# Start-up order of the attention blocks and of the experts block: constant loads, memsets, first weight splits and the semaphores that gate them

A Trainium2 kernel in raw Bass, reviewed for correctness before it was run.

## The reference

~~~python
import numpy as np
import jax
import jax.numpy as jnp
def _softmax(x, axis=-1):
    return jax.nn.softmax(x, axis=axis)
def _gelu(x):
    return jax.nn.gelu(x, approximate=True)
def _silu(x):
    return jax.nn.silu(x)
def _sigmoid(x):
    return jax.nn.sigmoid(x)
def _layernorm(x, axis=-1, eps=1e-05):
    m = jnp.mean(x, axis=axis, keepdims=True)
    v = jnp.var(x, axis=axis, keepdims=True)
    return (x - m) / jnp.sqrt(v + eps)
def _scatter_add(tgt, idx, src, axis=0):
    return tgt.at[idx].add(src)
def _segment_sum(src, seg, n):
    return jax.ops.segment_sum(src, seg, n)
kernel_name = 'mk_decoder_postln_d1_seqx_r4_041e54'
def setup_inputs(seed: int=0):
    np.random.seed(seed)
    _w = jnp.asarray
    def _rec_inputs():
        import jax
        import jax.numpy as jnp
        _rk = jax.random.key(seed)
        x = 7.22e-05 + 1 * jax.random.normal(jax.random.fold_in(_rk, 1), (64, 128, 256), jnp.float32)
        _lenS = 128 - jax.random.randint(jax.random.fold_in(_rk, 7), (64,), 0, max(1, 128 // 4) + 1, jnp.int32)
        _lenS2 = 128 - jax.random.randint(jax.random.fold_in(_rk, 8), (64,), 0, max(1, 128 // 4) + 1, jnp.int32)
        _ctx_1024P = jax.random.normal(jax.random.fold_in(_rk, 11), (64, 16, 256), jnp.float32)
        _ctx_1024c = jax.random.dirichlet(jax.random.fold_in(_rk, 511), 0.3 * jnp.ones((16,), jnp.float32), (64, 128))
        _ctx_1024t = jnp.einsum('bsk,bkd->bsd', _ctx_1024c, _ctx_1024P)
        _ctx_1024t = _ctx_1024t * jax.lax.rsqrt(jnp.mean(jnp.square(_ctx_1024t)) + 1e-12) * 0.953939
        ctx_1024 = 4.13588e-05 + 0.999923 * (_ctx_1024t + 0.3 * jax.random.normal(jax.random.fold_in(_rk, 611), (64, 128, 256), jnp.float32))
        return (x, ctx_1024)
    x, ctx_1024 = _rec_inputs()
    def _L0_attn_setup():
        import jax, jax.numpy as jnp
        import numpy as np
        NUM_HEADS = 16
        N_EMBD = 256
        def alibi_bias(num_heads: int, seq_len: int) -> jnp.ndarray:
            pos = jnp.arange(seq_len, dtype=jnp.float32)
            dgrid = pos[None, :] - pos[:, None]
            slopes = 2.0 ** (-8.0 / num_heads * (jnp.arange(num_heads, dtype=jnp.float32) + 1.0))
            bias = slopes[:, None, None] * dgrid[None, :, :]
            return jnp.where(dgrid[None, :, :] > 0, -jnp.inf, bias)
        key = jax.random.key(seed)
        k1, k2, k3 = jax.random.split(key, 3)
        B, L, E = (2, 512, N_EMBD)
        x = jax.random.normal(k1, (B, L, E), dtype=jnp.float32)
        w_in = jax.random.normal(k2, (3 * E, E), dtype=jnp.float32) * 0.02
        w_out = jax.random.normal(k3, (E, E), dtype=jnp.float32) * 0.02
        return {'x': x, 'w_in': w_in, 'w_out': w_out}
    _L0_attn_all = _L0_attn_setup()
    _L0_attn_in = {k: v for k, v in _L0_attn_all.items() if k in ('w_in', 'w_out')}
    del _L0_attn_all
    def _L0_xattn_setup():
        import jax, jax.numpy as jnp
        import numpy as np
        B, S, D, H = (4, 512, 256, 16)
        DK = D // H
        def _split_heads(x):
            b, s, _ = x.shape
            return x.reshape(b, s, H, DK).transpose(0, 2, 1, 3)
        key = jax.random.key(seed)
        ks = jax.random.split(key, 8)
        scale = 1.0 / np.sqrt(D)
        return {'q': jax.random.normal(ks[0], (B, S, D), jnp.float32), 'k': jax.random.normal(ks[1], (B, S, D), jnp.float32), 'v': jax.random.normal(ks[2], (B, S, D), jnp.float32), 'Wq': jax.random.normal(ks[3], (D, D), jnp.float32) * scale, 'bq': jnp.zeros((D,), jnp.float32), 'Wk': jax.random.normal(ks[4], (D, D), jnp.float32) * scale, 'bk': jnp.zeros((D,), jnp.float32), 'Wv': jax.random.normal(ks[5], (D, D), jnp.float32) * scale, 'bv': jnp.zeros((D,), jnp.float32), 'Wo': jax.random.normal(ks[6], (D, D), jnp.float32) * scale, 'bo': jnp.zeros((D,), jnp.float32)}
    _L0_xattn_all = _L0_xattn_setup()
    _L0_xattn_in = {k: v for k, v in _L0_xattn_all.items() if k in ('Wq', 'bq', 'Wk', 'bk', 'Wv', 'bv', 'Wo', 'bo')}
    del _L0_xattn_all
    def _L0_ffn_setup():
        import jax, jax.numpy as jnp
        import numpy as np
        import math
        E = 8
        K = 2
        CF = 1.2
        D = 256
        H = 1024
        key = jax.random.key(seed)
        k0, k1, k2, k3 = jax.random.split(key, 4)
        B, T = (8, 512)
        x_btd = jax.random.normal(k0, (B, T, D), jnp.float32)
        Wr = jax.random.normal(k1, (D, E), jnp.float32) / np.sqrt(D)
        br = jnp.zeros((E,), jnp.float32)
        W1 = jax.random.normal(k2, (E, D, H), jnp.float32) / np.sqrt(D)
        b1 = jnp.zeros((E, H), jnp.float32)
        W2 = jax.random.normal(k3, (E, H, D), jnp.float32) / np.sqrt(H)
        b2 = jnp.zeros((E, D), jnp.float32)
        return dict(x_btd=x_btd, Wr=Wr, br=br, W1=W1, b1=b1, W2=W2, b2=b2)
    _L0_ffn_all = _L0_ffn_setup()
    _L0_ffn_in = {k: v for k, v in _L0_ffn_all.items() if k in ('Wr', 'br', 'W1', 'b1', 'W2', 'b2')}
    del _L0_ffn_all
    return {'x': x, 'ctx_1024': ctx_1024, 'L0_attn_w_in': _L0_attn_in['w_in'], 'L0_attn_w_out': _L0_attn_in['w_out'], 'L0_xattn_Wq': _L0_xattn_in['Wq'], 'L0_xattn_bq': _L0_xattn_in['bq'], 'L0_xattn_Wk': _L0_xattn_in['Wk'], 'L0_xattn_bk': _L0_xattn_in['bk'], 'L0_xattn_Wv': _L0_xattn_in['Wv'], 'L0_xattn_bv': _L0_xattn_in['bv'], 'L0_xattn_Wo': _L0_xattn_in['Wo'], 'L0_xattn_bo': _L0_xattn_in['bo'], 'L0_ffn_Wr': _L0_ffn_in['Wr'], 'L0_ffn_br': _L0_ffn_in['br'], 'L0_ffn_W1': _L0_ffn_in['W1'], 'L0_ffn_b1': _L0_ffn_in['b1'], 'L0_ffn_W2': _L0_ffn_in['W2'], 'L0_ffn_b2': _L0_ffn_in['b2']}
def reference(x, ctx_1024, L0_attn_w_in, L0_attn_w_out, L0_xattn_Wq, L0_xattn_bq, L0_xattn_Wk, L0_xattn_bk, L0_xattn_Wv, L0_xattn_bv, L0_xattn_Wo, L0_xattn_bo, L0_ffn_Wr, L0_ffn_br, L0_ffn_W1, L0_ffn_b1, L0_ffn_W2, L0_ffn_b2):
    import jax
    import jax.numpy as jnp
    def _L0_attn_ref(x, w_in, w_out):
        import jax, jax.numpy as jnp
        import numpy as np
        NUM_HEADS = 16
        N_EMBD = 256
        def alibi_bias(num_heads: int, seq_len: int) -> jnp.ndarray:
            pos = jnp.arange(seq_len, dtype=jnp.float32)
            dgrid = pos[None, :] - pos[:, None]
            slopes = 2.0 ** (-8.0 / num_heads * (jnp.arange(num_heads, dtype=jnp.float32) + 1.0))
            bias = slopes[:, None, None] * dgrid[None, :, :]
            return jnp.where(dgrid[None, :, :] > 0, -jnp.inf, bias)
        B, L, E = x.shape
        H = NUM_HEADS
        D = E // H
        qkv = jnp.einsum('ble,fe->blf', x, w_in)
        q, k, v = jnp.split(qkv, 3, axis=-1)
        def to_heads(t):
            return t.reshape(B, L, H, D).transpose(0, 2, 1, 3)
        q, k, v = (to_heads(q), to_heads(k), to_heads(v))
        scale = 1.0 / jnp.sqrt(jnp.asarray(D, dtype=x.dtype))
        scores = jnp.einsum('bhqd,bhkd->bhqk', q, k) * scale
        scores = scores + alibi_bias(H, L)[None]
        attn = jax.nn.softmax(scores, axis=-1)
        ctx = jnp.einsum('bhqk,bhkd->bhqd', attn, v)
        ctx = ctx.transpose(0, 2, 1, 3).reshape(B, L, E)
        return jnp.einsum('ble,fe->blf', ctx, w_out)
    def _L0_xattn_ref(q, k, v, Wq, bq, Wk, bk, Wv, bv, Wo, bo):
        import jax, jax.numpy as jnp
        import numpy as np
        B, S, D, H = (4, 512, 256, 16)
        DK = D // H
        def _split_heads(x):
            b, s, _ = x.shape
            return x.reshape(b, s, H, DK).transpose(0, 2, 1, 3)
        Q = _split_heads(q @ Wq + bq)
        K = _split_heads(k @ Wk + bk)
        V = _split_heads(v @ Wv + bv)
        scores = jnp.einsum('bhqd,bhkd->bhqk', Q, K)
        weights = jax.nn.softmax(scores, axis=-1)
        x = jnp.einsum('bhqk,bhkd->bhqd', weights, V)
        x = x.transpose(0, 2, 1, 3).reshape(q.shape[0], -1, D)
        return x @ Wo + bo
    def _L0_ffn_ref(x_btd, Wr, br, W1, b1, W2, b2):
        import jax, jax.numpy as jnp
        import numpy as np
        import math
        E = 8
        K = 2
        CF = 1.2
        D = 256
        H = 1024
        B, T, Dm = x_btd.shape
        N = B * T
        x = x_btd.reshape(N, Dm)
        cap = int(math.ceil(CF * N / E))
        probs = jax.nn.softmax(x @ Wr + br, axis=-1)
        gates, ids = jax.lax.top_k(probs, K)
        flat_ids = ids.reshape(-1)
        flat_g = gates.reshape(-1)
        M = N * K
        order = jnp.lexsort((-flat_g, flat_ids))
        s_ids = flat_ids[order]
        s_tok = (order // K).astype(jnp.int32)
        s_g = flat_g[order]
        counts = jnp.bincount(flat_ids, length=E)
        starts = jnp.concatenate([jnp.zeros((1,), counts.dtype), jnp.cumsum(counts)[:-1]])
        rank = jnp.arange(M) - starts[s_ids]
        valid = rank < cap
        pos = jnp.where(valid, s_ids * cap + rank, E * cap)
        disp_tok = jnp.zeros((E * cap + 1,), jnp.int32).at[pos].set(s_tok)[:E * cap]
        disp_g = jnp.zeros((E * cap + 1,), x.dtype).at[pos].set(s_g)[:E * cap]
        xg = x[disp_tok].reshape(E, cap, Dm)
        h = jax.nn.silu(jnp.einsum('ecd,edh->ech', xg, W1) + b1[:, None, :])
        out = jnp.einsum('ech,ehd->ecd', h, W2) + b2[:, None, :]
        gated = out * disp_g.reshape(E, cap, 1)
        y = jnp.zeros((N, Dm), x.dtype).at[disp_tok].add(gated.reshape(E * cap, Dm))
        return y.reshape(B, T, Dm)
    x = _layernorm(x + _L0_attn_ref(x, L0_attn_w_in, L0_attn_w_out), axis=-1)
    x = _layernorm(x + _L0_xattn_ref(x, ctx_1024, ctx_1024, L0_xattn_Wq, L0_xattn_bq, L0_xattn_Wk, L0_xattn_bk, L0_xattn_Wv, L0_xattn_bv, L0_xattn_Wo, L0_xattn_bo), axis=-1)
    x = _layernorm(x + _L0_ffn_ref(x, L0_ffn_Wr, L0_ffn_br, L0_ffn_W1, L0_ffn_b1, L0_ffn_W2, L0_ffn_b2), axis=-1)
    return x
_drawn_inputs = setup_inputs
def setup_inputs(seed=0):
    import zlib
    import numpy as np
    out = dict(_drawn_inputs(seed))
    spreads = {'L0_xattn_bq': (0.0, 0.1),
     'L0_xattn_bk': (0.0, 0.8),
     'L0_xattn_bv': (0.0, 0.1),
     'L0_xattn_bo': (0.0, 0.1),
     'L0_ffn_br': (0.0, 0.1),
     'L0_ffn_b1': (0.0, 0.317),
     'L0_ffn_b2': (0.0, 0.1)}
    factors = {}
    for name, (base, spread) in spreads.items():
        noise = np.random.default_rng([zlib.crc32(name.encode()), seed]).standard_normal(out[name].shape)
        drawn = base * np.exp(spread * noise) if base else spread * noise
        out[name] = jnp.asarray(drawn.astype(out[name].dtype))
    for name, factor in factors.items():
        out[name] = (out[name] * factor).astype(out[name].dtype)
    return out
~~~

## The kernel before

This version passed the check below.

Parts that the change does not touch are left out, as marked.

~~~python
import concourse.bass as bass
from concourse import mybir
from contextlib import ExitStack
FP32 = mybir.dt.float32
BF16 = mybir.dt.bfloat16
FP32R = mybir.dt.float32r
ALU = mybir.AluOpType
ACT = mybir.ActivationFunctionType
AX = mybir.AxisListType.X
P = 128
D = 256
H = 16
DK = D // H
NB = 4
G = NB * P
HALVES = D // P
HEADS_HALF = H // HALVES
QUADS = H // 4
PAIRS = H // 2
PAIR = 2 * DK
VW = 32
RING = 4
EPS = 1e-5
def wait(eng, sem, value):
    if not isinstance(value, int) or value > 0:
        eng.wait_ge(sem, value)
def wait_apart(engine, scratch, *waits):
    for sem, value in waits:
        engine.wait_ge(sem, value)
    tile, turn = scratch
    turn[0] = turn[0] % (tile.shape[1] - 1) + 1
    engine.tensor_tensor(tile[:, turn[0]:turn[0] + 1], tile[:, 0:1], tile[:, 0:1], ALU.add)
def matmul3(nc, out, left, right, start, stop, pick_l, pick_r):
    for n, (a, b) in enumerate(((0, 0), (0, 1), (1, 0))):
        last = nc.tensor.matmul(out, pick_l(left, a), pick_r(right, b), start=(start and n == 0), stop=(stop and n == 2))
    return last
def attention_block(nc, causal, groups, x_in, ctx_in, x_outs, qk_dram, w, consts):
    kv_own = ctx_in is not None
    n_tr = HALVES * (2 if kv_own else 1)
    n_proj = n_tr + 2 * HALVES
# ... lines 41 to 43 left out
    with ExitStack() as c:
        def sb(name, shape, dt=FP32):
            return c.enter_context(nc.sbuf_tensor(tag + name, shape, dt))
        def sem(name):
            return c.enter_context(nc.semaphore(tag + name))
# ... lines 49 to 75 left out
        rstd = sb("rstd", [P, NB])
        minus_half = sb("minus_half", [P, NB])
        scratch_v = (sb("scratch_v", [P, 9]), [0])
        scratch_p = (sb("scratch_p", [P, 65]), [0])
        if causal:
            bias_tab = sb("bias_tab", [P, H, P], BF16)
        if kv_own:
            bq = sb("bq", [P, HALVES])
            bk = sb("bk", [P, HALVES])
            bv = sb("bv", [P, D])
            bo = sb("bo", [P, D])
        A = [c.enter_context(nc.psum_tensor(f"{tag}A{i}", [P, G], FP32)) for i in range(RING)]
        B = [c.enter_context(nc.psum_tensor(f"{tag}B{i}", [P, G], FP32)) for i in range(2)]
        C = [c.enter_context(nc.psum_tensor(f"{tag}C{i}", [P, G], FP32)) for i in range(2)]
        const_in = sem("const_in")
        sel_in = sem("sel_in")
        table_in = sem("table_in")
        const_ready = sem("const_ready")
        x_loaded = [sem(f"x_loaded{i}") for i in range(2)]
        c_loaded = [sem(f"c_loaded{i}") for i in range(2)]
        y_stored = [sem(f"y_stored{i}") for i in range(2)]
        a_full = sem("a_full")
        b_full = sem("b_full")
        b_done = sem("b_done")
        lo_done = sem("lo_done")
        c_full = sem("c_full")
        c_done = sem("c_done")
        max_done = sem("max_done")
        m2_ready = sem("m2_ready")
        exp_done = sem("exp_done")
        sel_done = sem("sel_done")
        cleared = sem("cleared")
        q_stored = sem("q_stored")
        k_stored = sem("k_stored")
# ... lines 110 to 166 left out
                for par in range(2):
                    body(it * 2 + par, par)
            body(groups - 2, 0)
            body(groups - 1, 1)
        def par_of(fn, g, par, *a):
            gg = g if isinstance(g, int) else 4 + par
            return fn(gg, *a) % 2
        @block.sync
        def _(sp):
            n = 0
            for i, name in enumerate(("wq", "wk", "wv", "wo")):
                sp.dma_start(y_stage[:, i], w[name].rearrange("(t p) n -> p t n", p=P)).then_inc(const_in, 16)
                n += 16
            sp.dma_start(ident[:], consts["ident"]).then_inc(const_in, 16)
            n += 16
            if kv_own:
                sp.dma_start(bq[:], w["bq"].rearrange("(t p) -> p t", p=P), allow_slow_non_contiguous=True).then_inc(const_in, 16)
                sp.dma_start(bk[:], w["bk"].rearrange("(t p) -> p t", p=P), allow_slow_non_contiguous=True).then_inc(const_in, 16)
                sp.dma_start(bv[:], w["bv"].rearrange("(a n) -> a n", a=1).to_broadcast([P, D])).then_inc(const_in, 16)
                sp.dma_start(bo[:], w["bo"].rearrange("(a n) -> a n", a=1).to_broadcast([P, D])).then_inc(const_in, 16)
                n += 64
            def load(g, par):
                rows = bass.ds(g * G, G)
                sp.dma_start(x[:, par], x_in[rows, :].rearrange("(b p) n -> p b n", p=P)).then_inc(x_loaded[par], 16)
                if kv_own:
                    sp.dma_start(ctx[:, par], ctx_in[rows, :].rearrange("(b p) n -> p b n", p=P)).then_inc(c_loaded[par], 16)
            load(0, 0)
            load(1, 1)
            sp.dma_start(pr[:, 0], consts["sel_causal" if causal else "sel"]).then_inc(sel_in, 16)
            if causal:
                sp.dma_start(pr[:, 1], consts["bias_tab"]).then_inc(table_in, 16)
                sp.dma_start(on_stage, consts["coarse_mask"]).then_inc(table_in, 16)
            def store_qk(g, par):
                for i, stored in enumerate((q_stored, k_stored)):
                    wait(sp, lo_done, lo_p(g, n_tr + i * HALVES + 1) + 1)
                    sp.dma_start(qk_dram[par, i].rearrange("a t p n -> p (a t) n"),
                                 qk[:, i].rearrange("p a t n -> p (a t) n").bitcast(FP32)).then_inc(stored, 16)
            BLOCKS = tuple(enumerate(((0, 0), (0, 1), (1, 0))))
            def load_q(par, half):
                heads = half * HEADS_HALF
                for block, (part, _) in BLOCKS:
                    for a in range(2):
                        row = block * PAIR + a * DK
                        src = qk_dram[par, 0, part, half].rearrange("(j a d) n -> a d j n", a=2, d=DK)[a]
                        sp.dma_start(qq[row:row + DK, heads + a:heads + HEADS_HALF:2, :].bitcast(FP32), src).then_inc(qk_loaded[half], 16)
            def load_k(par, half):
                pairs = slice(half * PAIRS // HALVES, (half + 1) * PAIRS // HALVES)
                for block, (_, part) in BLOCKS:
                    src = qk_dram[par, 1, part, half].rearrange("(j r) n -> r j n", r=PAIR)
                    sp.dma_start(kk[block * PAIR:(block + 1) * PAIR, pairs, :].bitcast(FP32), src).then_inc(qk_loaded[half], 16)
            sp.wait_ge(cleared, 2)
            store_qk(0, 0)
            sp.wait_ge(q_stored, 16)
# ... lines 220 to 240 left out
                    load_q(1 - par, 1)
                    load_k(1 - par, 1)
                if not is_first(g):
                    store(g - 1, 1 - par)
                if isinstance(g, int) and g == groups - 1:
                    store(g, par)
            steps(sp, 0, step)
            for i in range(2):
                sp.wait_ge(y_stored[i], 16 * len(x_outs) * (groups // 2))
        CONST_N = 16 * (5 + (4 if kv_own else 0))
        @block.tensor
        def _(pe):
            pe.wait_ge(const_in, CONST_N)
            pe.wait_ge(const_ready, 1)
            def c_begin(idx):
                wait(pe, c_done, idx - 1)
            def after_projection(g, i):
                pe.wait_ge(lo_done, lo_p(g, i) + 1)
            def transposes(g, par, src, loaded, first):
                pe.wait_ge(loaded[par], (g - par) * 8 + 16)
                for half in range(HALVES):
                    i = first + half
                    if i < HALVES and isinstance(g, int) and g == 1:
# ... lines 264 to 348 left out
            def weigh(g, par, quad):
# ... lines 350 to 353 left out
                else:
                    after_projection(g + 1, n_proj - 2 + quad)
                wait(pe, sel_done if causal else exp_done, g * H + 4 * quad + 4)
                if quad == 0:
                    wait(pe, c_done, c_v(g, 1) + 1)
# ... lines 359 to 373 left out
            def output_back(g, par):
                for half in range(HALVES):
# ... lines 376 to 382 left out
                    for n in range(NB):
                        last = nc.tensor.matmul(b[:, n * P:(n + 1) * P], on[:, n, half * P:(half + 1) * P], ident[:],
                                                start=True, stop=True, is_transpose=True)
                    last.then_inc(b_full, 1)
            def output(g, par):
                pe.wait_ge(lo_done, lo_o(g, 1) + 1)
                for i in range(2):
                    c_begin(c_out(g, i))
                    b = C[par_of(c_out, g, par, i)]
                    for j in range(2):
                        n = 2 * i + j
                        for t in range(HALVES):
                            last = matmul3(nc, b[:, j * D:(j + 1) * D], oT, wo, t == 0, t == HALVES - 1,
                                           lambda o_, a, t=t, n=n: o_[:, a, t, n * P:(n + 1) * P],
                                           lambda w_, a, t=t: w_[:, a, t, :])
                    last.then_inc(c_full, 1)
            transposes(0, 0, x, x_loaded, 0)
            if kv_own:
                transposes(0, 0, ctx, c_loaded, HALVES)
            of_q, of_k = (0, (xT, wq)), (1, (cT, wk))
            project_qk(0, 0, (of_q, of_k))
            project_v(0, 0)
            score_max(0, 0, range(0, H // 2))
            def step(g, par):
                more = not is_last(g)
                if more:
                    transposes(g + 1, 1 - par, x, x_loaded, 0)
                score_max(g, par, range(8, 10))
                if not is_first(g):
                    output_back(g - 1, 1 - par)
                score_max(g, par, range(10, 13))
                if not is_first(g):
                    output(g - 1, 1 - par)
                score_max(g, par, range(13, 14))
                if more and kv_own:
                    transposes(g + 1, 1 - par, ctx, c_loaded, HALVES)
                score_max(g, par, range(14, H))
# ... lines 420 to 448 left out
        def _(act):
            act.wait_ge(const_in, CONST_N)
            def copy_in(g, par, banks):
                for i in banks:
# ... lines 453 to 470 left out
            def exps(g, par, quad):
# ... lines 472 to 475 left out
                for n in range(NB):
                    turn = 4 * quad + n
                    act.wait_ge(a_full, g * 2 * H + H + turn + 1)
                    nc.scalar.activation(pr[:, quad % 2, n, :], A[turn % RING][:, :], ACT.Exp).then_inc(exp_done, 1)
            def copy_quad(g, par, quad):
                act.wait_ge(b_full, b_oq(g, quad) + 1)
# ... lines 482 to 511 left out
        @block.vector
        def _(dve):
            chain = {"n": 0, "base": 0}
            def link(ins):
                chain["n"] += 1
                ins.then_inc(dve_chain, 1)
                dve.wait_ge(dve_chain, chain["base"] + chain["n"])
            if not causal:
                nc.vector.memset(mT[:, :], 0.0)
            nc.vector.memset(kk[3 * PAIR:P, :, :].bitcast(FP32), 0.0).then_inc(cleared, 1)
            link(nc.vector.memset(v[:, :, :, :], 0.0))
            nc.vector.memset(v[:, :, :, DK:DK + 1], 1.0)
            nc.vector.memset(minus_half[:, :], -0.5)
            nc.vector.memset(scratch_v[0][:, :], 0.0)
            nc.vector.memset(scratch_p[0][:, :], 0.0)
            dve.wait_ge(const_in, CONST_N)
            nc.vector.tensor_copy(ident_b[:], ident[:])
            dve.wait_ge(sel_in, 16)
            if causal:
                dve.wait_ge(table_in, 32)
                nc.vector.tensor_copy(mT[:, :], on_stage)
                nc.vector.tensor_copy(bias_tab[:].rearrange("p h k -> p (h k)"),
                                      pr[:, 1].rearrange("p a b -> p (a b)"))
            nc.vector.tensor_copy(sel[:].rearrange("p h k -> p (h k)"),
                                  pr[:, 0].rearrange("p a b -> p (a b)"))
            for i, wt in enumerate((wq, wk, wv, wo)):
                ins = nc.vector.tensor_copy(wt[:, 0], y_stage[:, i])
            link(ins)
            for i, wt in enumerate((wq, wk, wv, wo)):
                ins = nc.vector.tensor_tensor(wt[:, 1], y_stage[:, i], wt[:, 0].bitcast(FP32), ALU.subtract)
            ins.then_inc(const_ready, 1)
            START = chain["n"]
            def rest(g, par, i):
                idx = b_p(g, i)
# ... lines 546 to 594 left out
            def take_max(g, par):
                dve.wait_ge(c_full, c_m(g) + 1)
                b = C[par_of(c_m, g, par)]
                nc.vector.tensor_copy(mT[0:2 * H, :], b[0:2 * H, :].bitcast(BF16)[:, 0:G]).then_inc(c_done, 1)
            def normalise_quad(g, par, quad):
                dve.wait_ge(c_full, c_quad(g, quad) + 1)
# ... lines 601 to 632 left out
            def layernorm_apply(g, par):
                dve.wait_ge(stats_done, g + 1)
                dve.wait_ge(rstd_done, g + 1)
                for n in range(NB):
                    ins = nc.vector.tensor_scalar(y[:, par, n, :], y[:, par, n, :], mv[:, n, 0:1], rstd[:, n:n + 1],
                                                  ALU.subtract, ALU.mult)
                ins.then_inc(y_ready, 1)
            for i in range(n_proj):
                rest(0, 0, i)
            take_v(0, 0)
            maxes(0, 0, range(0, H // 2))
            def step(g, par):
                first = isinstance(g, int) and g == 0
                last = isinstance(g, int) and g == groups - 1
                links = 1 + QUADS + 1
                chain["base"], chain["n"] = START + g * links - (0 if first else 1), 0
                if not last:
                    for i in range(HALVES):
                        rest(g + 1, 1 - par, i)
# ... lines 652 to 685 left out
                if last:
                    for half in range(HALVES):
                        rest_o(g, par, half)
                    residual(g, par)
                    layernorm_stats(g, par)
                    layernorm_apply(g, par)
            steps(dve, 0, step)
        @block.gpsimd
        def _(pool):
            nc.gpsimd.memset(qq[:, :, :].bitcast(FP32), 0.0).then_inc(cleared, 1)
            pool.wait_ge(const_in, CONST_N)
            pool.wait_ge(const_ready, 1)
            def clear_future(g, par, heads):
                for h in heads:
                    wait_apart(nc.gpsimd, scratch_p, (exp_done, g * H + h + 1))
                    t = pr[:, (h // 4) % 2, h % 4, :].rearrange("p (n k) -> p n k", n=NB)
                    nc.gpsimd.affine_select(out=t, in_=t, compare_op=ALU.is_ge, fill=0.0, base=0,
                                            pattern=[[0, NB], [1, P]], channel_multiplier=-1).then_inc(sel_done, 1)
            def keep_residual(g, par):
                waits = [(x_loaded[par], (g - par) * 8 + 16)]
                if not (isinstance(g, int) and g < 2):
                    waits.append((c_done, c_out(g - 2, 1) + 1))
                wait_apart(nc.gpsimd, scratch_p, *waits)
                if kv_own:
                    ins = nc.gpsimd.tensor_tensor(xr[:, par], x[:, par], bo[:, :].unsqueeze(1).to_broadcast([P, NB, D]), ALU.add)
                else:
                    ins = nc.gpsimd.tensor_copy(xr[:, par], x[:, par])
                ins.then_inc(xr_ready, 1)
            def inverse_deviation(g, chained):
                waits = [(stats_done, g + 1)]
                if not (isinstance(g, int) and g == 0):
                    waits.append((y_ready, g))
                wait_apart(nc.gpsimd, scratch_p, *waits)
                nc.gpsimd.tensor_scalar(rstd[:, :], mv[:, :, 1], EPS, None, ALU.add).then_inc(pool_chain, 1)
                pool.wait_ge(pool_chain, g + 1)
                nc.gpsimd.tensor_tensor(rstd[:, :], rstd[:, :], minus_half[:, :], ALU.pow).then_inc(rstd_done, 1)
            keep_residual(0, 0)
            def step(g, par):
                last = isinstance(g, int) and g == groups - 1
                if not last:
                    keep_residual(g + 1, 1 - par)
                if causal:
                    clear_future(g, par, range(0, 4))
                if not (isinstance(g, int) and g == 0):
                    inverse_deviation(g - 1, 0)
                if causal:
                    clear_future(g, par, range(4, H))
                if last:
                    inverse_deviation(g, 0)
            steps(pool, 0, step)
I32 = mybir.dt.int32
E = 8
HID = 1024
HT = HID // P
BITS = 30
BITS_TURN = 5
def logits_block(nc, tiles, rows_dram, sum_dram, wr_dram, br_dram, ident_dram, logits):
    groups = tiles // NB
    LOADS = 4
    with ExitStack() as c:
        ident = c.enter_context(nc.sbuf_tensor("lg_ident", [P, P], FP32))
        wr = c.enter_context(nc.sbuf_tensor("lg_wr", [P, HALVES, E], FP32))
        br = c.enter_context(nc.sbuf_tensor("lg_br", [E, 1], FP32))
        zero = c.enter_context(nc.sbuf_tensor("lg_zero", [P, D + E], FP32))
        x2 = c.enter_context(nc.sbuf_tensor("lg_x2", [P, LOADS, NB, D], FP32))
        xT = c.enter_context(nc.sbuf_tensor("lg_xT", [P, 2, HALVES, G], FP32))
        lT = c.enter_context(nc.sbuf_tensor("lg_lT", [E, 2, G], FP32))
        tb = [c.enter_context(nc.psum_tensor(f"lg_T{i}", [P, G], FP32)) for i in range(4)]
        lb = [c.enter_context(nc.psum_tensor(f"lg_L{i}", [E, G], FP32)) for i in range(2)]
        bb = [c.enter_context(nc.psum_tensor(f"lg_B{i}", [P, NB, E], FP32)) for i in range(2)]
        const_in = c.enter_context(nc.semaphore("lg_const_in"))
        x_loaded = [c.enter_context(nc.semaphore(f"lg_x_loaded{i}")) for i in range(LOADS)]
        zero_made = c.enter_context(nc.semaphore("lg_zero_made"))
        zeroed = c.enter_context(nc.semaphore("lg_zeroed"))
        t_full = c.enter_context(nc.semaphore("lg_t_full"))
        a_copied = c.enter_context(nc.semaphore("lg_a_copied"))
        d_copied = c.enter_context(nc.semaphore("lg_d_copied"))
        l_full = c.enter_context(nc.semaphore("lg_l_full"))
        l_done = c.enter_context(nc.semaphore("lg_l_done"))
        b_full = c.enter_context(nc.semaphore("lg_b_full"))
        b_done = c.enter_context(nc.semaphore("lg_b_done"))
        block = c.enter_context(nc.Block())
        @block.sync
        def _(sp):
            sp.dma_start(ident[:], ident_dram).then_inc(const_in, 16)
            sp.dma_start(wr[:], wr_dram.rearrange("(t p) n -> p t n", p=P)).then_inc(const_in, 16)
            sp.dma_start(br[:], br_dram.rearrange("(p a) -> p a", a=1)).then_inc(const_in, 16)
            for g in range(groups):
                if g >= LOADS:
# ... lines 775 to 782 left out
        def _(pe):
            pe.wait_ge(const_in, 48)
            def logits_of(g):
                pe.wait_ge(a_copied, g + 1)
# ... lines 787 to 834 left out
        def _(dve):
# ... lines 836 to 840 left out
            nc.vector.memset(zero[:], 0.0).then_inc(zero_made, 1)
            dve.wait_ge(const_in, 48)
            for g in range(groups):
                dve.wait_ge(t_full, g + 1)
# ... lines 845 to 850 left out
def route_block(nc, tiles, cap, logits, rows_dram, ids_dram, consts):
    LT = -(-cap // P)
    ROWS = E * LT
    dump = ROWS * P
    BATCH = 16
    Q = 2 * tiles
    CH = P // E
    F = tiles * P // CH
    TJ = F // P
    with ExitStack() as c:
        def sb(name, shape, dt=FP32):
            return c.enter_context(nc.sbuf_tensor("rt_" + name, shape, dt))
        def sem(name):
            return c.enter_context(nc.semaphore("rt_" + name))
# ... lines 865 to 912 left out
        bi = c.enter_context(nc.psum_tensor("rt_I", [P, 2, ROWS], FP32))
        bt = c.enter_context(nc.psum_tensor("rt_T", [P, G], FP32))
        bc = c.enter_context(nc.psum_tensor("rt_C", [P, 8], FP32))
# ... lines 916 to 926 left out
        def _(sp):
            for dst, name in ((ident, "ident"), (same, "same_expert"), (before, "before"), (ebase, "ebase"), (iota8, "iota8"),
                              (iota_row, "iota_row"), (lane, "lane"), (dummy, "dummy_row")):
                sp.dma_start(dst[:], consts[name]).then_inc(const_in, 16)
            sp.wait_ge(gates_made, 1)
            sp.dma_start(rows_dram[0:tiles * P, D:D + E].rearrange("(t p) e -> p t e", p=P), gate_rows[:]).then_inc(gates_stored, 16)
# ... lines 933 to 937 left out
        def _(act):
            act.wait_ge(routed, 1)
            nc.scalar.activation(pr[:, :, :], pr[:, :, :], ACT.Exp).then_inc(act_done, 1)
            for b in range(Q // BATCH):
                act.wait_ge(rows_hit, b + 1)
# ... lines 943 to 945 left out
        def _(pe):
            pe.wait_ge(const_in, 128)
            pe.wait_ge(routed, 2)
            for j in range(TJ):
# ... lines 950 to 952 left out
            with pe.Fori(0, BITS // BITS_TURN) as turn:
                for k in range(BITS_TURN):
                    pe.wait_ge(counted, turn * BITS_TURN + (k + 1))
                    nc.tensor.matmul(bc[:, 0:1], same[:], cnt[:], start=True, stop=True).then_inc(total, 1)
            pe.wait_ge(routed, 3)
            nc.tensor.matmul(bc[:, 2:4], before[:], tot[:], start=True, stop=True)
            nc.tensor.matmul(bc[:, 4:6], same[:], tot[:], start=True, stop=True).then_inc(pe_done, 1)
            pe.wait_ge(routed, 4)
            for j in range(TJ):
# ... lines 962 to 974 left out
        def _(dve):
# ... lines 976 to 986 left out
            link(v.tensor_reduce(col[:], logits[:], AX, ALU.max))
            v.tensor_tensor(pr[:], logits[:], wide(col[:]), ALU.subtract).then_inc(routed, 1)
            dve.wait_ge(act_done, 1)
            link(v.tensor_reduce(col2[:], pr[:], AX, ALU.add))
            link(v.reciprocal(col[:], col2[:]))
            link(v.tensor_tensor(pr[:], pr[:], wide(col[:]), ALU.mult))
            dve.wait_ge(const_in, 128)
            link(v.tensor_reduce(gates[:, 0, :], pr[:], AX, ALU.max))
            lower = iota8[:].unsqueeze(1).to_broadcast([P, tiles, E])
# ... lines 996 to 1075 left out
        @block.gpsimd
        def _(pool):
            pool.wait_ge(routed, 5)
            for b in range(Q // BATCH):
                pool.wait_ge(rows_hit, b + 1)
                qs = slice(b * BATCH, (b + 1) * BATCH)
                t0 = b * BATCH % tiles
# ... lines 1083 to 1085 left out
def experts_block(nc, cap, rows_dram, ids_dram, sum_dram, w, consts):
    LT = -(-cap // P)
    NC = 3
# ... lines 1089 to 1093 left out
    W = max(widths)
    UP = 4
    HR = 4
    assert LT % 2 == 0 and W <= G
    with ExitStack() as c:
        def sb(name, shape, dt=FP32):
            return c.enter_context(nc.sbuf_tensor("ex_" + name, shape, dt))
        def sem(name):
            return c.enter_context(nc.semaphore("ex_" + name))
# ... lines 1103 to 1121 left out
        T = [c.enter_context(nc.psum_tensor(f"ex_T{i}", [P, G], FP32)) for i in range(2)]
        U = [c.enter_context(nc.psum_tensor(f"ex_U{i}", [P, G], FP32)) for i in range(UP)]
        Dn = [c.enter_context(nc.psum_tensor(f"ex_D{i}", [P, D], FP32)) for i in range(2)]
# ... lines 1125 to 1173 left out
        def _(sp):
            sp.dma_start(ident[:], consts["ident"]).then_inc(ident_in, 16)
            def load_w(e):
                ix = bass.ds(e, 1)
# ... lines 1178 to 1181 left out
            def load_small(e, j):
                ix = bass.ds(e, 1)
                sp.dma_start(b1[:, j], w["b1"][ix].rearrange("a (t p) -> p (a t)", p=P),
                             allow_slow_non_contiguous=True).then_inc(small_in, 16)
                sp.dma_start(b2[:, j], w["b2"][ix].to_broadcast([P, D])).then_inc(small_in, 16)
                sp.dma_start(mask[:, j], consts["expert_mask"][ix].to_broadcast([P, E])).then_inc(small_in, 16)
            load_ids(0, 0)
            load_w(0)
# ... lines 1190 to 1205 left out
        def _(pe):
            pe.wait_ge(ident_in, 16)
            def transpose_x(e, j, ch):
                s = e * NC + ch
                pr = par(j, ch)
                pe.wait_ge(x_loaded[pr], gathered(e, j, ch))
                for half in range(HALVES):
                    wait(pe, x_lo, s * 2 + half - 1)
# ... lines 1214 to 1251 left out
        def _(act):
            def round_x(e, j, ch):
                s = e * NC + ch
                for half in range(HALVES):
                    act.wait_ge(t_full, s * 2 + half + 1)
                    if half == 0 and not first_steps(e, ch, 2):
                        act.wait_ge(u_full, (s - 1) * HT)
                    nc.scalar.copy(xT[:, par(j, ch), 0, half, :widths[ch]], T[half][:, 0:widths[ch]]).then_inc(x_hi, 1)
            def round_w(e, j, which):
                if which == 0:
                    act.wait_ge(w_in, 32 * (e + 1))
                    if not (isinstance(e, int) and e < 2):
                        act.wait_ge(d_full, LT * (e - 1))
                src, dst = ((w1_in, w1), (w2_in, w2))[which]
                nc.scalar.copy(dst[:, j, 0], src[:]).then_inc(w_hi, 1)
            round_x(0, 0, 0)
            round_w(0, 0, 0)
            round_w(0, 0, 1)
            def body(e, j, ch):
                s = e * NC + ch
                n = widths[ch]
                nx = shifted(e, j, ch, 1)
                if exists(nx[0], 0):
                    round_x(*nx)
                if ch == 0:
                    act.wait_ge(small_in, 48 * (e + 1))
                for m in range(HT):
                    act.wait_ge(u_full, s * HT + m + 1)
# ... lines 1280 to 1289 left out
        def _(dve):
            def gates_of(e, j, ch):
# ... lines 1292 to 1299 left out
                nc.vector.tensor_tensor(chosen[:, 0:nt, :], xg[:, par(j, ch), 0:nt, D:D + E],
                                        mask[:, j, :].unsqueeze(1).to_broadcast([P, nt, E]), ALU.mult).then_inc(chosen_ready, 1)
                dve.wait_ge(chosen_ready, s + 1)
                nc.vector.tensor_reduce(gate[:, ch, 0:nt], chosen[:, 0:nt, :], AX, ALU.add).then_inc(gate_ready, 1)
            def rest_x(e, j, ch):
                s = e * NC + ch
                n = widths[ch]
                for half in range(HALVES):
                    dve.wait_ge(x_hi, s * 2 + half + 1)
                    nc.vector.tensor_tensor(xT[:, par(j, ch), 1, half, :n], T[half][:, 0:n],
                                            xT[:, par(j, ch), 0, half, :n].bitcast(FP32), ALU.subtract).then_inc(x_lo, 1)
            def rest_w(e, j, which):
                dve.wait_ge(w_hi, 2 * e + which + 1)
                src, dst = ((w1_in, w1), (w2_in, w2))[which]
# ... lines 1314 to 1321 left out
            def take_o(e, j, ch):
                pr = par(j, ch)
                wait(dve, o_ready, tiles_before(e, ch))
                if not first_steps(e, ch, 2):
                    dve.wait_ge(added, tiles_before(*shifted(e, j, ch, -1)[::2]) * 16)
                for b, (off, n) in enumerate(tiles_of[ch]):
                    dve.wait_ge(d_full, tiles_before(e, ch) + b + 1)
                    nc.vector.tensor_tensor(raw[0:n, b, :], Dn[(starts[ch] + b) % 2][0:n, :],
                                            b2[0:n, j, :], ALU.add).then_inc(d_done, 1)
                dve.wait_ge(gate_ready, e * NC + ch + 1)
                for b, (off, n) in enumerate(tiles_of[ch]):
                    dve.wait_ge(d_done, tiles_before(e, ch) + b + 1)
                    nc.vector.tensor_scalar(o[0:n, pr, b, :], raw[0:n, b, :], gate[0:n, ch, b:b + 1], None,
                                            ALU.mult).then_inc(o_ready, 1)
            nc.vector.memset(scratch_p[0][:], 0.0)
            nc.vector.memset(xg[:], 0.0).then_inc(cleared, 1)
            gates_of(0, 0, 0)
            rest_x(0, 0, 0)
            rest_w(0, 0, 0)
            rest_w(0, 0, 1)
            def body(e, j, ch):
                nx = shifted(e, j, ch, 1)
                if exists(nx[0], 0):
                    gates_of(*nx)
                    rest_x(*nx)
                rest_h(e, j, ch)
                if ch > 0 and exists(e + 1, 0):
                    rest_w(e + 1, 1 - j, ch - 1)
                if not first_steps(e, ch, 1):
                    take_o(*shifted(e, j, ch, -1))
            pairwise(dve, body)
            take_o(E - 1, 1, NC - 1)
        @block.gpsimd
        def _(pool):
            pool.wait_ge(cleared, 1)
            def gather(e, j, ch):
                s = e * NC + ch
# ... lines 1359 to 1362 left out
                if not first_steps(e, ch, 2 * NC):
                    waits.append((added, tiles_before(*shifted(e, j, ch, -2 * NC + 1)[::2]) * 16))
                wait_apart(nc.gpsimd, scratch_p, (ids_in, 16 * (e + 1)), *waits)
                nc.gpsimd.tensor_copy(out_ids[:, j, ch, 0:parts[ch]], ids[:, j, starts[ch]:starts[ch] + parts[ch]]).then_inc(ids_kept, 1)
                wait_apart(nc.gpsimd, scratch_p, (ids_kept, s + 1))
                for b, (off, n) in enumerate(tiles_of[ch]):
                    at = starts[ch] + b
                    nc.gpsimd.indirect_dma_start(xg[0:n, pr, b, :], None, rows_dram,
                                                 bass.IndirectOffsetOnAxis(ap=ids[0:n, j, at:at + 1], axis=0),
                                                 bounds_check=rows_dram.shape[0] - 1).then_inc(x_loaded[pr], 16)
            def scatter(e, j, ch):
                pr = par(j, ch)
                for b, (off, n) in enumerate(tiles_of[ch]):
# ... lines 1376 to 1379 left out
                    if b == 0:
                        waits.append((ids_kept, e * NC + ch + 1))
                    wait_apart(nc.gpsimd, scratch_p, *waits)
                    nc.gpsimd.indirect_dma_start(sum_dram, bass.IndirectOffsetOnAxis(ap=out_ids[0:n, j, ch, b:b + 1], axis=0),
                                                 o[0:n, pr, b, :], None, bounds_check=sum_dram.shape[0] - 1,
# ... lines 1385 to 1394 left out
            scatter(E - 1, 1, NC - 1)
            pool.wait_ge(added, 16 * E * LT)
def norm_block(nc, tiles, sum_dram, out_dram):
    groups = tiles // NB
    with ExitStack() as c:
        def sb(name, shape, dt=FP32):
            return c.enter_context(nc.sbuf_tensor("nm_" + name, shape, dt))
        def sem(name):
            return c.enter_context(nc.semaphore("nm_" + name))
# ... lines 1404 to 1423 left out
        @block.gpsimd
        def _(pool):
            nc.gpsimd.memset(minus_half[:], -0.5).then_inc(made, 1)
            pool.wait_ge(made, 1)
            for g in range(groups):
                ts = slice(g * NB, (g + 1) * NB)
                pool.wait_ge(stats_done, g + 1)
                nc.gpsimd.tensor_scalar(shift[:, ts], mv[:, ts, 0], -1.0, None, ALU.mult)
                nc.gpsimd.tensor_scalar(rstd[:, ts], mv[:, ts, 1], EPS, None, ALU.add).then_inc(pool_chain, 1)
                pool.wait_ge(pool_chain, 2 * g + 1)
                nc.gpsimd.tensor_tensor(rstd[:, ts], rstd[:, ts], minus_half[:], ALU.pow).then_inc(pool_chain, 1)
                pool.wait_ge(pool_chain, 2 * g + 2)
                nc.gpsimd.tensor_tensor(shift[:, ts], shift[:, ts], rstd[:, ts], ALU.mult).then_inc(rstd_done, 1)
        @block.vector
        def _(dve):
# ... lines 1439 to 1456 left out
def decoder_layer(nc, ins, out):
# ... lines 1458 to 1461 left out
    x1 = nc.dram_tensor("x1", [tokens, D], FP32, kind="Internal").ap()
    rows = nc.dram_tensor("rows", [tokens + P, D + E], FP32, kind="Internal").ap()
    total = nc.dram_tensor("total", [tokens + P, D], FP32, kind="Internal").ap()
    qk = nc.dram_tensor("qk", [2, 2, 2, HALVES, P, G], FP32, kind="Internal").ap()
    lists = nc.dram_tensor("lists", [E, P, -(-cap // P)], I32, kind="Internal").ap()
# ... lines 1467 to 1471 left out
def moe(nc, tokens, cap, ins, rows, total, lists, out):
    tiles = tokens // P
    with ExitStack() as c:
        logits = c.enter_context(nc.sbuf_tensor("logits", [P, tiles, E], FP32))
# ... lines 1476 to 1479 left out
def tables(tokens):
# ... lines 1481 to 1508 left out
    iota8 = np.tile(np.arange(E, dtype=np.float32) - E, (P, 1))
    return {"ident": np.eye(P, dtype=np.float32), "head_mask": head_mask, "sel": sel.reshape(P, 4, G),
# ... lines 1511 to 1513 left out
            "iota_row": np.tile(np.arange(P, dtype=np.float32), (P, 1)), "lane": pos.astype(np.float32).reshape(P, 1),
            "dummy_row": (tokens + P + pos).astype(np.float32).reshape(P, 1), "expert_mask": np.eye(E, dtype=np.float32)}
def kernel(**inputs):
# ... lines 1517 to 1534 left out
    for name, v in arrays.items():
        v = _np.ascontiguousarray(v)
        feed["in_" + name] = v
        ins[name] = nc.dram_tensor("in_" + name, v.shape, _mybir.dt.from_np(v.dtype), kind="ExternalInput").ap()
    out = nc.dram_tensor("out", (b * s, d), _mybir.dt.float32, kind="ExternalOutput").ap()
# ... lines 1540 to 1543 left out
~~~

## The change

The change shortens the prologue of each attention block. The identity matrix gets its own semaphore so that TensorE can transpose the first group while the weights still load. `const_ready` becomes a two-stage signal, weights first and tables second, and several memsets move to GpSimd or later in the VectorE stream. In the experts block the first weight split runs before the first token split, and only the tile of `xg` that is gathered in part is cleared.

~~~diff
--- before.py
+++ after.py
@@ -17,8 +17,9 @@
 HEADS_HALF = H // HALVES
 QUADS = H // 4
 PAIRS = H // 2
 PAIR = 2 * DK
+EXTRA = 3 * PAIR
 VW = 32
 RING = 4
 EPS = 1e-5
 def wait(eng, sem, value):
@@ -86,12 +87,14 @@
             bo = sb("bo", [P, D])
         A = [c.enter_context(nc.psum_tensor(f"{tag}A{i}", [P, G], FP32)) for i in range(RING)]
         B = [c.enter_context(nc.psum_tensor(f"{tag}B{i}", [P, G], FP32)) for i in range(2)]
         C = [c.enter_context(nc.psum_tensor(f"{tag}C{i}", [P, G], FP32)) for i in range(2)]
+        ident_in = sem("ident_in")
         const_in = sem("const_in")
         sel_in = sem("sel_in")
         table_in = sem("table_in")
         const_ready = sem("const_ready")
+        scratch_ready = sem("scratch_ready")
         x_loaded = [sem(f"x_loaded{i}") for i in range(2)]
         c_loaded = [sem(f"c_loaded{i}") for i in range(2)]
         y_stored = [sem(f"y_stored{i}") for i in range(2)]
         a_full = sem("a_full")
@@ -172,26 +175,22 @@
             gg = g if isinstance(g, int) else 4 + par
             return fn(gg, *a) % 2
         @block.sync
         def _(sp):
-            n = 0
-            for i, name in enumerate(("wq", "wk", "wv", "wo")):
-                sp.dma_start(y_stage[:, i], w[name].rearrange("(t p) n -> p t n", p=P)).then_inc(const_in, 16)
-                n += 16
-            sp.dma_start(ident[:], consts["ident"]).then_inc(const_in, 16)
-            n += 16
-            if kv_own:
-                sp.dma_start(bq[:], w["bq"].rearrange("(t p) -> p t", p=P), allow_slow_non_contiguous=True).then_inc(const_in, 16)
-                sp.dma_start(bk[:], w["bk"].rearrange("(t p) -> p t", p=P), allow_slow_non_contiguous=True).then_inc(const_in, 16)
-                sp.dma_start(bv[:], w["bv"].rearrange("(a n) -> a n", a=1).to_broadcast([P, D])).then_inc(const_in, 16)
-                sp.dma_start(bo[:], w["bo"].rearrange("(a n) -> a n", a=1).to_broadcast([P, D])).then_inc(const_in, 16)
-                n += 64
+            sp.dma_start(ident[:], consts["ident"]).then_inc(ident_in, 16)
             def load(g, par):
                 rows = bass.ds(g * G, G)
                 sp.dma_start(x[:, par], x_in[rows, :].rearrange("(b p) n -> p b n", p=P)).then_inc(x_loaded[par], 16)
                 if kv_own:
                     sp.dma_start(ctx[:, par], ctx_in[rows, :].rearrange("(b p) n -> p b n", p=P)).then_inc(c_loaded[par], 16)
             load(0, 0)
+            for i, name in enumerate(("wq", "wk", "wv", "wo")):
+                sp.dma_start(y_stage[:, i], w[name].rearrange("(t p) n -> p t n", p=P)).then_inc(const_in, 16)
+            if kv_own:
+                sp.dma_start(bq[:], w["bq"].rearrange("(t p) -> p t", p=P), allow_slow_non_contiguous=True).then_inc(const_in, 16)
+                sp.dma_start(bk[:], w["bk"].rearrange("(t p) -> p t", p=P), allow_slow_non_contiguous=True).then_inc(const_in, 16)
+                sp.dma_start(bv[:], w["bv"].rearrange("(a n) -> a n", a=1).to_broadcast([P, D])).then_inc(const_in, 16)
+                sp.dma_start(bo[:], w["bo"].rearrange("(a n) -> a n", a=1).to_broadcast([P, D])).then_inc(const_in, 16)
             load(1, 1)
             sp.dma_start(pr[:, 0], consts["sel_causal" if causal else "sel"]).then_inc(sel_in, 16)
             if causal:
                 sp.dma_start(pr[:, 1], consts["bias_tab"]).then_inc(table_in, 16)
@@ -246,13 +245,12 @@
                     store(g, par)
             steps(sp, 0, step)
             for i in range(2):
                 sp.wait_ge(y_stored[i], 16 * len(x_outs) * (groups // 2))
-        CONST_N = 16 * (5 + (4 if kv_own else 0))
+        CONST_N = 16 * (4 + (4 if kv_own else 0))
         @block.tensor
         def _(pe):
-            pe.wait_ge(const_in, CONST_N)
-            pe.wait_ge(const_ready, 1)
+            pe.wait_ge(ident_in, 16)
             def c_begin(idx):
                 wait(pe, c_done, idx - 1)
             def after_projection(g, i):
                 pe.wait_ge(lo_done, lo_p(g, i) + 1)
@@ -398,11 +396,13 @@
                     last.then_inc(c_full, 1)
             transposes(0, 0, x, x_loaded, 0)
             if kv_own:
                 transposes(0, 0, ctx, c_loaded, HALVES)
+            pe.wait_ge(const_ready, 1)
             of_q, of_k = (0, (xT, wq)), (1, (cT, wk))
             project_qk(0, 0, (of_q, of_k))
             project_v(0, 0)
+            pe.wait_ge(const_ready, 2)
             score_max(0, 0, range(0, H // 2))
             def step(g, par):
                 more = not is_last(g)
                 if more:
@@ -517,24 +517,11 @@
                 ins.then_inc(dve_chain, 1)
                 dve.wait_ge(dve_chain, chain["base"] + chain["n"])
             if not causal:
                 nc.vector.memset(mT[:, :], 0.0)
-            nc.vector.memset(kk[3 * PAIR:P, :, :].bitcast(FP32), 0.0).then_inc(cleared, 1)
-            link(nc.vector.memset(v[:, :, :, :], 0.0))
-            nc.vector.memset(v[:, :, :, DK:DK + 1], 1.0)
-            nc.vector.memset(minus_half[:, :], -0.5)
             nc.vector.memset(scratch_v[0][:, :], 0.0)
-            nc.vector.memset(scratch_p[0][:, :], 0.0)
+            nc.vector.memset(scratch_p[0][:, :], 0.0).then_inc(scratch_ready, 1)
             dve.wait_ge(const_in, CONST_N)
-            nc.vector.tensor_copy(ident_b[:], ident[:])
-            dve.wait_ge(sel_in, 16)
-            if causal:
-                dve.wait_ge(table_in, 32)
-                nc.vector.tensor_copy(mT[:, :], on_stage)
-                nc.vector.tensor_copy(bias_tab[:].rearrange("p h k -> p (h k)"),
-                                      pr[:, 1].rearrange("p a b -> p (a b)"))
-            nc.vector.tensor_copy(sel[:].rearrange("p h k -> p (h k)"),
-                                  pr[:, 0].rearrange("p a b -> p (a b)"))
             for i, wt in enumerate((wq, wk, wv, wo)):
                 ins = nc.vector.tensor_copy(wt[:, 0], y_stage[:, i])
             link(ins)
             for i, wt in enumerate((wq, wk, wv, wo)):
@@ -638,8 +625,20 @@
                                                   ALU.subtract, ALU.mult)
                 ins.then_inc(y_ready, 1)
             for i in range(n_proj):
                 rest(0, 0, i)
+            nc.vector.memset(v[:, :, :, DK + 1:VW], 0.0)
+            nc.vector.memset(v[:, :, :, DK:DK + 1], 1.0)
+            dve.wait_ge(ident_in, 16)
+            nc.vector.tensor_copy(ident_b[:], ident[:])
+            dve.wait_ge(sel_in, 16)
+            if causal:
+                dve.wait_ge(table_in, 32)
+                nc.vector.tensor_copy(mT[:, :], on_stage)
+                nc.vector.tensor_copy(bias_tab[:].rearrange("p h k -> p (h k)"),
+                                      pr[:, 1].rearrange("p a b -> p (a b)"))
+            nc.vector.tensor_copy(sel[:].rearrange("p h k -> p (h k)"),
+                                  pr[:, 0].rearrange("p a b -> p (a b)")).then_inc(const_ready, 1)
             take_v(0, 0)
             maxes(0, 0, range(0, H // 2))
             def step(g, par):
                 first = isinstance(g, int) and g == 0
@@ -691,11 +690,15 @@
                     layernorm_apply(g, par)
             steps(dve, 0, step)
         @block.gpsimd
         def _(pool):
+            nc.gpsimd.memset(kk[EXTRA:P, :, :].bitcast(FP32), 0.0).then_inc(cleared, 1)
+            pool.wait_ge(cleared, 1)
             nc.gpsimd.memset(qq[:, :, :].bitcast(FP32), 0.0).then_inc(cleared, 1)
             pool.wait_ge(const_in, CONST_N)
-            pool.wait_ge(const_ready, 1)
+            pool.wait_ge(scratch_ready, 1)
+            nc.gpsimd.memset(minus_half[:, :], -0.5).then_inc(pool_chain, 1)
+            pool.wait_ge(pool_chain, 1)
             def clear_future(g, par, heads):
                 for h in heads:
                     wait_apart(nc.gpsimd, scratch_p, (exp_done, g * H + h + 1))
                     t = pr[:, (h // 4) % 2, h % 4, :].rearrange("p (n k) -> p n k", n=NB)
@@ -716,9 +719,9 @@
                 if not (isinstance(g, int) and g == 0):
                     waits.append((y_ready, g))
                 wait_apart(nc.gpsimd, scratch_p, *waits)
                 nc.gpsimd.tensor_scalar(rstd[:, :], mv[:, :, 1], EPS, None, ALU.add).then_inc(pool_chain, 1)
-                pool.wait_ge(pool_chain, g + 1)
+                pool.wait_ge(pool_chain, g + 2)
                 nc.gpsimd.tensor_tensor(rstd[:, :], rstd[:, :], minus_half[:, :], ALU.pow).then_inc(rstd_done, 1)
             keep_residual(0, 0)
             def step(g, par):
                 last = isinstance(g, int) and g == groups - 1
@@ -1263,11 +1266,11 @@
                     if not (isinstance(e, int) and e < 2):
                         act.wait_ge(d_full, LT * (e - 1))
                 src, dst = ((w1_in, w1), (w2_in, w2))[which]
                 nc.scalar.copy(dst[:, j, 0], src[:]).then_inc(w_hi, 1)
-            round_x(0, 0, 0)
             round_w(0, 0, 0)
             round_w(0, 0, 1)
+            round_x(0, 0, 0)
             def body(e, j, ch):
                 s = e * NC + ch
                 n = widths[ch]
                 nx = shifted(e, j, ch, 1)
@@ -1333,13 +1336,13 @@
                     dve.wait_ge(d_done, tiles_before(e, ch) + b + 1)
                     nc.vector.tensor_scalar(o[0:n, pr, b, :], raw[0:n, b, :], gate[0:n, ch, b:b + 1], None,
                                             ALU.mult).then_inc(o_ready, 1)
             nc.vector.memset(scratch_p[0][:], 0.0)
-            nc.vector.memset(xg[:], 0.0).then_inc(cleared, 1)
+            nc.vector.memset(xg[:, :, parts[-1] - 1, :], 0.0).then_inc(cleared, 1)
+            rest_w(0, 0, 0)
+            rest_w(0, 0, 1)
             gates_of(0, 0, 0)
             rest_x(0, 0, 0)
-            rest_w(0, 0, 0)
-            rest_w(0, 0, 1)
             def body(e, j, ch):
                 nx = shifted(e, j, ch, 1)
                 if exists(nx[0], 0):
                     gates_of(*nx)
~~~

## The check

The check is the build for the chip, then a run in the instruction-level simulator with its race detector on. The run must end, and the outputs must be finite and agree with the reference within bounds. The ways it can end:

A. it passes
B. a data race: two accesses to the same memory (SBUF, PSUM or DRAM) that nothing orders, a PSUM bank conflict among them
C. a semaphore race: a wait that different increments can meet, or an increment or clear that is not ordered with a wait and can change what the wait sees
D. deadlock or hang: instructions wait on each other for ever, whether the build finds the cycle, the simulator stops, or the run times out
E. NaN or inf turns up in an output or on the way
F. wrong values: finite, but they differ from the reference by more than the check allows
G. a read of memory that was never written or still holds another tile's data, or an access out of bounds
H. the build refuses the kernel: no space, an operand or instruction that the hardware rules do not allow, or a check of the builder such as low-precision accumulation
I. the chip stops the program with an error

## The review, before the run

**TensorE without `const_in`.** Its early reads are `ident`, now gated by `pe.wait_ge(ident_in, 16)`, and `x`/`ctx`, gated by `loaded[par]`. The weights follow `pe.wait_ge(const_ready, 1)`, on the last subtract of the split. The table copies follow `pe.wait_ge(const_ready, 2)`, on the `sel` copy, the last of `ident_b`, `mT`, `bias_tab` and `sel`. The excerpt does not show the projections, but nothing shown suggests that they use `ident_b` or `sel`.

**Staging buffers.** `pr` holds the tables until VectorE copies them. ACT first writes `pr` in `exps`, after `a_full` reaches H+1. Those matmuls follow TensorE's wait for 2, so the chain is closed. `y_stage` is read before `const_ready` 1 and `on_stage` before 2, while the later uses of `y` and `on` come after scores. By their names these are views of `y` and `on`, which the early transposes do not touch.

**`mT` written twice.** The table copy now comes after the last prologue `link`, and `take_max` overwrites rows 0 to 31. `take_max` waits `c_full`, whose matmul follows TensorE's wait for `const_ready` 2, so the first write is complete.

**`v`.** The memsets cover columns 17 to 31 and column 16, and `take_v` should fill 0 to 15. These are disjoint bytes, so the dropped `link` is not needed. TensorE reads `v` after `take_v`'s `c_done`, which comes later in VectorE's order. This interleaved layout deserves some doubt if the detector compares bounding ranges.

**Counts.**
- `const_in`: four weights plus four biases make 64 or 128, equal to `CONST_N`.
- `cleared`: two GpSimd increments with `pool.wait_ge(cleared, 1)` between them. SP waits for 2 before loading `qq`/`kk`.
- `pool_chain`: the `minus_half` memset gives 1 and group g gives g+2, which matches `g + 2`.
- `START` falls from 2 to 1 because one `link` is gone. The base is computed from `START`, so it follows.
- `scratch_ready`: one increment on the `scratch_p` memset, waited for by GpSimd before its first `wait_apart`.
- `scratch_v` and the non-causal `mT` memset still precede a `link`.

**Deadlock.** SP issues the `sel` and table loads before its first wait. VectorE's wait for `sel_in` comes after all `rest(0, 0, i)`, so TensorE can finish its projections. The two V banks start empty, so `project_v` needs no `take_v`. For the prologue's calls: Only `score_max` needs stage 2, and that signal precedes `take_v`.

**Experts order.** ACT runs both `round_w`, then `round_x`. VectorE runs both `rest_w`, then `gates_of` and `rest_x`. `round_w` needs only `w_in`, and `rest_w` only `w_hi`. The per-semaphore order is unchanged. TensorE's first two transposes wait for `x_lo` at −1 and 0, so nothing there waits on the moved work.

**The smaller `xg` memset deserves the least trust.** With 8192 tokens, cap is 1229 and LT is 10, and `used` rounds cap up to 1230, so the last tile has 78 rows. `gates_of` reads `xg[:, par(j, ch), 0:nt, D:D + E]` on all 128 partitions. Rows 78 to 127 of tile `parts[-1] - 1` are therefore read without being gathered, and the memset covers that tile in every slot. Tiles start on whole id columns (`at = starts[ch] + b`), so every other tile has 128 rows.

The other danger is the `dummy_row` table, tokens+P+lane. If used directly as an id it exceeds `bounds_check`. Among an expert's first 1229 slots, empty ones appear only when it has fewer than 1229 assignments, while the mean is 16384/8 = 2048. Chunk 2 of expert 0 should reuse the slot that chunk 0 filled. An expert with fewer than 1229 assignments is improbable under this router, with biases of about 0.1.

GpSimd waits `cleared` before any gather, so the memset and the DMA are ordered.

**Legality and numerics.** The `kk` memset starts at partition 96 with 32 partitions, as on VectorE before. No arithmetic changes.

Chances: A 0.87, B 0.04, C 0.01, D 0.02, E 0.02, F 0.01, G 0.02, H 0.01, I 0.00.
Forecast: A

## The result

The version passed the check.

## An earlier try

An earlier version of this change failed with a data race:

~~~text
RaceCondition: Serialization hazard (Pool instruction with Q7 core 0 writing SBUF partitions 96-111 then Pool instruction with Q7 core 6 writing SBUF partitions 96-111): the earlier instruction is Pool instruction #5 and engine Pool is only synchronized with Pool instructions through #4 when the current instruction issues; two Q7 cores both reading, or both writing, the same 16 SBUF partitions at the same time can corrupt data and hang the Pool engine (seen on trn2 hardware). Make the Pool engine wait for the earlier instruction's completion before it issues the current one.
Earlier instruction:
I-4505 :  PL Memset out=[dt.float32@self_kk_set+393216:[[4096, 32], [1, 4096]]] mode=Const constant=0  update:S[self_cleared]++1
Current instruction:
I-4506 :  PL Memset out=[dt.float32@self_qq_set:[[8192, 128], [1, 8192]]] mode=Const constant=0  update:S[self_cleared]++1
~~~

From that version to this one:

~~~diff
--- before.py
+++ after.py
@@ -686,18 +686,19 @@
                     for half in range(HALVES):
                         rest_o(g, par, half)
                     residual(g, par)
                     layernorm_stats(g, par)
                     layernorm_apply(g, par)
             steps(dve, 0, step)
         @block.gpsimd
         def _(pool):
             nc.gpsimd.memset(kk[EXTRA:P, :, :].bitcast(FP32), 0.0).then_inc(cleared, 1)
+            pool.wait_ge(cleared, 1)
             nc.gpsimd.memset(qq[:, :, :].bitcast(FP32), 0.0).then_inc(cleared, 1)
             pool.wait_ge(const_in, CONST_N)
             pool.wait_ge(scratch_ready, 1)
             nc.gpsimd.memset(minus_half[:, :], -0.5).then_inc(pool_chain, 1)
             pool.wait_ge(pool_chain, 1)
             def clear_future(g, par, heads):
                 for h in heads:
                     wait_apart(nc.gpsimd, scratch_p, (exp_done, g * H + h + 1))
                     t = pr[:, (h // 4) % 2, h % 4, :].rearrange("p (n k) -> p n k", n=NB)
~~~

## Which parts matter

Each of these was run through the same check:

- the change without its part at lines 194 to 402 (from `load(1, 1)`) of the kernel before: deadlocked ("DeadlockException: Deadlock detected! / simulate(): machine quiescent with 17 timeline(s) still parked — deadlock: /   core 0 I-3032: parked on SemWait { wait: SyncWait { sync_type: semaphore, id: 101, ant_name: Some("self_const_in"), wait_mode: sem_ge_imm, wait_value: Some(80), wait_reg: None }, receive_overhead_ns: 4 }")
- the change without its part at lines 642 to 697 (from `take_v(0, 0)`) of the kernel before: deadlocked ("DeadlockException: Deadlock detected! / simulate(): machine quiescent with 29 timeline(s) still parked — deadlock: /   core 0 I-3049: parked on SemWait { wait: SyncWait { sync_type: semaphore, id: 113, ant_name: Some("self_b_full"), wait_mode: sem_ge_imm, wait_value: Some(7), wait_reg: None }, receive_overhead_ns: 4 }")

## Why

**The two Pool memsets.** This is the place that the earlier try decides. `nc.gpsimd.memset(kk[EXTRA:P, :, :].bitcast(FP32), 0.0)` starts at partition 96 (96 × 4096 = 393216, the offset in the message). The message has Q7 core 0 writing partitions 96-111 there. The `qq` memset covers 128 partitions, and core 6 writes 96-111. Different tensors do not help, because the hazard is two cores on the same partitions. Without a wait this was a data race. `pool.wait_ge(cleared, 1)` now holds the second memset until the first has completed. Only the `kk` memset can have raised `cleared` by then, so the wait has one meaning. SP's `sp.wait_ge(cleared, 2)` still counts both. The next Pool memset, `minus_half[:, :]`, names partitions from 0 as `qq` does, so this hazard asks for no extra wait between them.

**`const_in` and `CONST_N`.** `ident` left `const_in`, so four weights give 64, and four biases raise that to 128 in the cross-attention block. `16 * (4 + (4 if kv_own else 0))` matches. In the run without the part from `load(1, 1)`, the weight loads were deleted but not put back, and the old constant 80 stayed. Nothing raises `const_in`, and the run parked on `self_const_in` at 80. An old constant alone would also hang, 64 against 80 (not run).

**`ident_in`.** TensorE's first wait is for the identity alone. The Trainium skill, page "DMA: Bandwidth & Descriptors", says that DMAs in flight on one semaphore can fill each other's count. A wait for 16 on a shared `const_in` would therefore not prove that `ident` had landed (not run).

**Two-stage `const_ready`.** In VectorE's code the weight split gives 1, the `rest` calls follow, the `sel` copy gives 2, and `take_v` comes after. In TensorE's code the wait for 1 precedes `project_qk`, and the wait for 2 follows `project_v` and precedes `score_max`. What VectorE needs from TensorE before it signals 2 is the first transposes and projections, and TensorE issues those before its wait for 2, so this pair forms no cycle. The run without the part from `take_v(0, 0)` lost the second increment and the `kk` memset. TensorE then stays at 2 after `project_v`, and SP at `cleared` 2 before `store_qk`. The printed waiter, on `self_b_full` at 7, fits a TensorE that stopped there. The other parked instructions are not printed.

**Chains.** The `minus_half` memset takes `pool_chain` to 1, and group g's add takes it to g+2, as waited. With `g + 1` left in place, the power could be issued before its input was complete (not run). `START` is computed from the links issued, so losing one link carries through.

**`v`.** The two memsets no longer overlap: columns 17 to 31 and column 16. The old full memset without its link would leave two overlapping writes with no wait between them (not run).

**`xg`.** Cap is 1229 and LT is 10, and `used` rounds cap up to 1230, so the last tile has 78 rows. `xg[:, :, parts[-1] - 1, :]` clears that tile in every slot, which covers the rows that `gates_of` reads without a gather.

**Not settled.** The pass covers the inputs that were run. How ids of empty list slots are formed is in lines left out, so routing that leaves an expert short is not shown. The experts reorder has no run of its own.

## On a chip

The tool message calls the Pool hazard one seen on trn2 hardware, and the added wait is the form it asks for; no chip run is shown. The pass also leaves open whether the new load order saves time, since the Trainium skill, page "DMA: Bandwidth & Descriptors", says that DMAs share the same 16 engines and need not complete in issue order.

## The review in hindsight

The forecast was right. The steps that carried it were the counts (64 and 128 against `CONST_N`, g+2 on `pool_chain`, two on `cleared`) and the ordering argument "Only `score_max` needs stage 2, and that signal precedes `take_v`". Both left-out runs bear on these places: with either part missing, the run deadlocked.

There is one real flaw. The review handled the wait between the Pool memsets as arithmetic: "two GpSimd increments with `pool.wait_ge(cleared, 1)` between them". It then noted "The `kk` memset starts at partition 96 with 32 partitions, as on VectorE before" under legality. It did not ask what moving that memset to Pool does to the split over the Q7 cores. The earlier try shows that this wait is what separates a pass from a data race. The code held the hint: one memset starts at `EXTRA`, the next at partition 0, and the skill page on GPSIMD says that consecutive Pool instructions are no barrier between cores.

It gave its least trust to the `xg` memset. Its check of the 78-row tile is sound, and no run shows a fault there.

## What to carry to other kernels

When an instruction moves from VectorE to GpSimd, compare its start partition with those of its Pool neighbours. If the starts differ, the partition ranges overlap and both instructions read there or both write there, two Q7 cores can reach the same 16 partitions even in different tensors, and a completion wait or an explicit drain is needed between them. When one DMA leaves a shared semaphore, change the expected total in the same step, and give data that is needed early its own semaphore. When one ready signal is split into stages, check that the producer can reach the later stage without work that the consumer does only after it.
